# A change to a kernel

A Trainium2 kernel in Tile. Each change is traced through the code before it is run; then its result is given, and at the end why.

## The inputs

From the reference program:

~~~python
kernel_name = 'mk_hybrid_d2_jaxref_r8_1f246b'
~~~

The reference program's inputs, by name, type and shape:

~~~text
L0_attn_a_x: float32 [4, 1024, 128]
L0_attn_a_Wq: float32 [128, 1024]
L0_attn_a_Wk: float32 [128, 1024]
L0_attn_a_Wv: float32 [128, 1024]
L0_attn_a_Wo: float32 [1024, 128]
L0_attn_a_bo: float32 [128]
L0_attn_b_ln_w: float32 [128]
L0_attn_b_ln_b: float32 [128]
L0_attn_b_uv_w: float32 [640, 128]
L0_attn_b_uv_b: float32 [640]
L0_attn_b_gamma: float32 [2, 128]
L0_attn_b_beta: float32 [2, 128]
L0_attn_b_w: float32 [127]
L0_attn_b_o_w: float32 [128, 256]
L0_attn_b_o_b: float32 [128]
L0_ffn_Wr: float32 [128, 8]
L0_ffn_W1: float32 [8, 128, 512]
L0_ffn_b1: float32 [8, 512]
L0_ffn_W2: float32 [8, 512, 128]
L0_ffn_b2: float32 [8, 128]
L1_attn_a_ln_gamma: float32 [128]
L1_attn_a_ln_beta: float32 [128]
L1_attn_a_W_in: float32 [512, 128]
L1_attn_a_conv_w: float32 [256, 1, 4]
L1_attn_a_conv_b: float32 [256]
L1_attn_a_W_xproj: float32 [48, 256]
L1_attn_a_W_dt: float32 [256, 16]
L1_attn_a_b_dt: float32 [256]
L1_attn_a_A_log: float32 [256, 16]
L1_attn_a_D_param: float32 [256]
L1_attn_a_W_out: float32 [128, 256]
L1_attn_b_W_attn: float32 [128, 384]
L1_attn_b_b_attn: float32 [384]
L1_attn_b_W_proj: float32 [128, 128]
L1_attn_b_b_proj: float32 [128]
L1_ffn_w_gate: int32 [384, 128]
L1_ffn_w_up: int32 [384, 128]
L1_ffn_w_down: int32 [128, 384]
~~~

## The kernel

This version passes the check below. Parts that the changes do not touch are left out, as marked.

~~~python
import math
from contextlib import ExitStack
import numpy as np
import concourse.bass as bass
import concourse.tile as tile
from concourse import mybir
from concourse._compat import with_exitstack
from concourse.masks import make_identity
F32 = mybir.dt.float32
BF16 = mybir.dt.bfloat16
I32 = mybir.dt.int32
AF = mybir.ActivationFunctionType
ALU = mybir.AluOpType
AX = mybir.AxisListType
PSUM = bass.MemoryType.PSUM
DRAM = bass.MemoryType.DRAM
P = 128
B = 4
T = 1024
C = 128
NC = T // P
EPS = 1e-5
HEADS = 16
DH_A = 64
DH_B = 8
NEXP = 8
TOPK = 2
FF = 512
# ... lines 29 to 32 left out
D_STATE = 16
# ... lines 34 to 36 left out
MASKED = -3.0e38
SPAN = T - P
def _log1p():
    n = 10
    at = 0.5 + 0.5 * np.cos(np.pi * (np.arange(n) + 0.5) / n)
# ... lines 42 to 44 left out
class Kernel:
    def __init__(self, ctx: ExitStack, tc: tile.TileContext, ins: dict, out):
        self.tc, self.nc, self.ins, self.out = tc, tc.nc, ins, out
        nc = self.nc
        self.const = ctx.enter_context(tc.tile_pool(name="const", bufs=1))
        self.dram = ctx.enter_context(tc.tile_pool(name="dram", bufs=1, space=DRAM))
        self.small = ctx.enter_context(tc.tile_pool(name="small", bufs=3))
# ... lines 52 to 57 left out
        self.ident = self.const.tile([P, P], F32, name="ident")
# ... lines 59 to 62 left out
    def load(self, pool, name, shape=None, src=None, dtype=F32, engine=None):
        ap = self.ins[name] if src is None else src
        t = pool.tile(list(shape or ap.shape), dtype, name="w_" + name)
        (engine or self.nc.sync).dma_start(t, ap)
        return t
    def broadcast_row(self, pool, name, width):
        t = pool.tile([P, width], F32, name="row_" + name)
        self.nc.sync.dma_start(t, self.ins[name].rearrange("(o n) -> o n", o=1).to_broadcast([P, width]))
        return t
    def evacuate(self, out, in_):
# ... lines 73 to 75 left out
        else:
            self.nc.scalar.copy(out, in_)
    def normalize(self, out, in_, n=NC):
# ... lines 79 to 86 left out
        nc.scalar.activation(rstd, mv[:, :, 1], AF.Sqrt, bias=self.eps)
        nc.vector.reciprocal(rstd, rstd)
        for c in range(n):
            nc.vector.tensor_scalar(
                out[:, c, :], in_[:, c, :], mv[:, c, 0:1], rstd[:, c : c + 1], ALU.subtract, ALU.mult
            )
    def transposed(self, psum, out, in_, weight=None, bias=None):
        nc = self.nc
        for h in range(2):
            pt = psum.tile([P, 512], F32, tag="pt", name="pt")
            for c in range(4):
                nc.tensor.transpose(pt[:, c * P : (c + 1) * P], in_[:, h * 4 + c, :], self.ident)
            dst = out[:, h * 512 : (h + 1) * 512]
            if weight is None:
                self.evacuate(dst, pt)
            else:
                nc.vector.tensor_scalar(dst, pt, weight, bias, ALU.mult, ALU.add)
    def xb(self, b):
        return self.x[:, b * NC : (b + 1) * NC, :]
class Causal:
    def __init__(self, k: Kernel, ctx: ExitStack):
        self.k = k
        tc, nc = k.tc, k.nc
        self.ps_s = ctx.enter_context(tc.tile_pool(name="ps_s", bufs=2, space=PSUM))
        self.ps_t = ctx.enter_context(tc.tile_pool(name="ps_t", bufs=2, space=PSUM))
        self.ps_o = ctx.enter_context(tc.tile_pool(name="ps_o", bufs=2, space=PSUM))
        self.sb = ctx.enter_context(tc.tile_pool(name="causal", bufs=2))
        one = ctx.enter_context(tc.tile_pool(name="causal1", bufs=1))
        self.ident_b = one.tile([P, P], BF16, name="ident_b")
        make_identity(nc, self.ident_b)
        self.mask = one.tile([P, P], BF16, name="mask")
        nc.gpsimd.memset(self.mask, 0.0)
        nc.gpsimd.affine_select(
            out=self.mask, in_=self.mask, compare_op=ALU.is_ge, fill=MASKED, base=0,
            pattern=[[-1, P]], channel_multiplier=1,
        )
        self.queue = []
    def scores(self, it):
        nc = self.k.nc
        q, kk, ib = it["q"], it["k"], it["ib"]
        width = (ib + 1) * P
        s = self.ps_s.tile([P, 1024], F32, tag="s", name="s")
        for lo in range(0, width, 512):
            hi = min(lo + 512, width)
            nc.tensor.matmul(
                s[:, lo:hi], q[:, ib * P : (ib + 1) * P], kk[:, lo:hi], start=True, stop=hi < width
            )
        nc.tensor.matmul(s[:, width - P : width], self.ident_b, self.mask, start=False, stop=True)
        top = self.k.small.tile([P, 1], F32, tag="top", name="top")
        nc.vector.tensor_reduce(top, s[:, :width], AX.X, ALU.max, negate=True)
        p = self.sb.tile([P, 1024], F32, tag="p", name="p")
        nc.scalar.activation(
            p[:, :width], s[:, :width], AF.Exp, bias=top, accum_out=it["sums"][:, ib : ib + 1]
        )
        it["p"] = p
    def turn(self, it):
        nc = self.k.nc
        width = (it["ib"] + 1) * P
        pt = self.sb.tile([P, 1024], F32, tag="pt", name="pt_sb")
        for lo in range(0, width, 512):
            hi = min(lo + 512, width)
            ps = self.ps_t.tile([P, 512], F32, tag="pt", name="ps")
            for c in range(lo, hi, P):
                nc.tensor.transpose(ps[:, c - lo : c - lo + P], it["p"][:, c : c + P], self.k.ident)
            self.k.evacuate(pt[:, lo:hi], ps[:, : hi - lo])
        it["pt"] = pt
    def values(self, it):
        nc = self.k.nc
        ib, o = it["ib"], it["o"]
        for jb in range(ib + 1):
            nc.tensor.matmul(
                o[:, ib, :], it["pt"][:, jb * P : (jb + 1) * P], it["v"](jb), start=jb == 0, stop=jb == ib
            )
        if ib == NC - 1:
            r = self.k.small.tile([P, NC], F32, tag="rsum", name="rsum")
            nc.vector.reciprocal(r, it["sums"])
            nc.vector.tensor_tensor(
                it["out"], o, r.unsqueeze(2).to_broadcast([P, NC, o.shape[2]]), ALU.mult
            )
            if it["then"] is not None:
                it["then"]()
    def step(self, it=None):
        self.queue.append(it)
        n = len(self.queue)
        if it is not None:
            self.scores(it)
        if n >= 2 and self.queue[n - 2] is not None:
            self.turn(self.queue[n - 2])
        if n >= 3 and self.queue[n - 3] is not None:
            self.values(self.queue[n - 3])
            self.queue[n - 3] = None
    def head(self, q, kk, v, d, out, then=None, between=None):
        sums = self.k.small.tile([P, NC], F32, tag="sums", name="sums")
        o = self.ps_o.tile([P, NC, d], F32, tag="o", name="o")
        for ib in range(NC):
            self.step(dict(q=q, k=kk, v=v, ib=ib, sums=sums, o=o, out=out, then=then))
            if between is not None and ib == 3:
                between()
    def flush(self):
        self.step()
# ... lines 187 to 202 stand in the diff
            scale = 1.0 / math.sqrt(DH_A)
            NP = HEADS // 2
            seq = {}
            def prepare(b):
                xl = one.tile([P, NC, C], F32, tag="xl", name="xl")
                k.normalize(xl, k.xb(b))
                xt = sb.tile([P, T], F32, tag="xt", name="xt")
                k.transposed(att.ps_t, xt, xl)
                nc.gpsimd.tensor_tensor(
                    k.xb(b), k.xb(b), bo.unsqueeze(1).to_broadcast([P, NC, C]), ALU.add
                )
                seq[b] = dict(xt=xt, ot=one.tile([P, NP, T], F32, tag="ot", name="ot"))
            def project(b, g):
                xt = seq[b]["xt"]
                cols = slice(g * P, (g + 1) * P)
                qt = sb.tile([P, T], F32, tag="qt", name="qt")
                kt = sb.tile([P, T], F32, tag="kt", name="kt")
                vv = sb.tile([P, NC, P], F32, tag="vv", name="vv")
                for h in range(2):
                    half = slice(h * 512, (h + 1) * 512)
                    ps = att.ps_t.tile([P, 512], F32, tag="pt", name="ps")
                    nc.tensor.matmul(ps, wq[:, cols], xt[:, half], start=True, stop=True)
                    nc.scalar.mul(qt[:, half], ps, scale)
                    ps = att.ps_t.tile([P, 512], F32, tag="pt", name="ps")
                    nc.tensor.matmul(ps, wk[:, cols], xt[:, half], start=True, stop=True)
                    nc.vector.tensor_copy(kt[:, half], ps)
                    ps = att.ps_t.tile([P, 512], F32, tag="pt", name="ps")
                    for c in range(4):
                        j = h * 4 + c
                        nc.tensor.matmul(
                            ps[:, c * P : (c + 1) * P], xt[:, j * P : (j + 1) * P], wv[:, cols],
# ... lines 234 to 236 left out
                return qt, kt, vv
            def turned_out(b, g, o):
                k.transposed(att.ps_t, seq[b]["ot"][:, g, :], o)
                if g == NP - 1:
                    for c in range(NC):
                        ps = att.ps_t.tile([P, 512], F32, tag="pt", name="ps")
                        for f in range(NP):
                            nc.tensor.matmul(
                                ps[:, :C], seq[b]["ot"][:, f, c * P : (c + 1) * P], wo[:, f, :],
                                start=f == 0, stop=f == NP - 1,
                            )
                        xc = k.x[:, b * NC + c, :]
                        nc.vector.tensor_tensor(xc, ps[:, :C], xc, ALU.add)
            pairs = [(b, g) for b in range(B) for g in range(NP)]
            projected = {}
            def ahead(n):
                if n < len(pairs):
                    b, g = pairs[n]
                    if g == 0:
                        prepare(b)
                    projected[n] = project(b, g)
            ahead(0)
            for n, (b, g) in enumerate(pairs):
                qt, kt, vv = projected.pop(n)
                o = sb.tile([P, NC, P], F32, tag="o", name="o_pair")
                for h in range(2):
                    rows = slice(h * DH_A, (h + 1) * DH_A)
                    att.head(
                        qt[rows, :], kt[rows, :], lambda jb, vv=vv, rows=rows: vv[:, jb, rows], DH_A,
                        o[:, :, rows],
                        then=(lambda b=b, g=g, o=o: turned_out(b, g, o)) if h == 1 else None,
                        between=(lambda n=n: ahead(n + 1)) if h == 1 else None,
                    )
            att.flush()
class Mixture:
    def __init__(self, k: Kernel):
        self.k, nc, w = k, k.nc, k.const
        self.wr = k.load(w, "Wr")
        self.w1 = k.load(w, "W1", [P, NEXP, FF], k.ins["W1"].rearrange("e c h -> c e h"))
        self.w2 = k.load(
            w, "W2", [P, NEXP, FF // P, C], k.ins["W2"].rearrange("e (g p) c -> p e g c", p=P)
        )
        self.b1 = k.load(w, "b1")
        self.b2 = k.broadcast_row(w, "b2", NEXP * C)
        self.rank = w.tile([P, NEXP], F32, name="rank")
        nc.gpsimd.iota(
            self.rank, [[-1, NEXP]], base=NEXP, channel_multiplier=0, allow_small_or_imprecise_dtypes=True
        )
        self.place = w.tile([P, CAP], F32, name="place")
        nc.gpsimd.iota(
            self.place, [[1, CAP]], base=0, channel_multiplier=0, allow_small_or_imprecise_dtypes=True
        )
        self.before = w.tile([P, P], F32, name="before")
        nc.gpsimd.memset(self.before, 1.0)
        nc.gpsimd.affine_select(
            out=self.before, in_=self.before, compare_op=ALU.is_gt, fill=0.0, base=0,
            pattern=[[1, P]], channel_multiplier=-1,
# ... lines 294 to 296 left out
    def __call__(self):
        k, tc, nc, ex = self.k, self.k.tc, self.k.nc, self
        NB = B * CAP
        with ExitStack() as ctx:
            one = ctx.enter_context(tc.tile_pool(name="m_one", bufs=1))
            sb = ctx.enter_context(tc.tile_pool(name="m_sb", bufs=2))
            dram = ctx.enter_context(tc.tile_pool(name="m_dram", bufs=1, space=DRAM))
            buf = one.tile([P, NEXP, B, CAP], F32, name="buf")
            rows = one.tile([P, B, NC, TOPK], I32, name="rows")
            share = one.tile([P, B, NC, TOPK], F32, name="share")
            y_rows = dram.tile([NEXP * NB, C], F32, name="y_rows")
            def route(b, xt, psum):
                lg = psum.tile([P, NC, NEXP], F32, tag="lg", name="lg")
                for c in range(NC):
                    nc.tensor.matmul(
                        lg[:, c, :], xt[:, c * P : (c + 1) * P], ex.wr, start=True, stop=True
                    )
                shape = [P, NC, NEXP]
                def wide(t):
                    return t.unsqueeze(2).to_broadcast(shape)
                def column(tag):
                    return k.small.tile([P, NC], F32, tag=tag, name=tag)
                top = column("top8")
                nc.vector.tensor_reduce(top, lg, AX.X, ALU.max)
                pr = sb.tile(shape, F32, tag="pr", name="pr")
                nc.vector.tensor_tensor(pr, lg, wide(top), ALU.subtract)
                nc.scalar.activation(pr, pr, AF.Exp)
# ... lines 324 to 327 left out
                hot, prob, first = [], [], []
# ... lines 329 to 360 left out
                for n in range(TOPK):
                    mine = sb.tile(shape, F32, tag="mine", name="mine")
                    nc.vector.tensor_tensor(mine, hot[n], pos, ALU.mult)
                    at = column(f"at{n}")
# ... lines 365 to 396 left out
            with tc.tile_pool(name="m_psum", bufs=2, space=PSUM) as psum, tc.tile_pool(
                name="m_acc", bufs=1, space=PSUM
            ) as accs:
                for b in range(B):
                    xl = sb.tile([P, NC, C], F32, tag="xl", name="xl")
                    k.normalize(xl, k.xb(b))
                    xt = sb.tile([P, T], F32, tag="xt", name="xt")
                    k.transposed(psum, xt, xl)
                    dispatch(b, xl, route(b, xt, psum), accs)
            with tc.tile_pool(name="m_ph", bufs=4, space=PSUM) as ps_h, tc.tile_pool(
                name="m_py", bufs=4, space=PSUM
            ) as ps_y:
                half = NB // 2
                for e in range(NEXP):
                    src = buf[:, e, :, :].rearrange("p b s -> p (b s)")
                    hid = sb.tile([P, FF // P, NB], F32, tag="hid", name="hid")
                    for g in range(FF // P):
                        for h in range(2):
# ... lines 415 to 419 left out
                            dst = hid[:, g, h * half : (h + 1) * half]
                            bias = ex.b1[:, e * (FF // P) + g : e * (FF // P) + g + 1]
# ... lines 422 to 427 left out
                        ps = ps_y.tile([P, C], F32, tag="py", name="py")
# ... lines 429 to 437 left out
                for b in range(B):
                    for c in range(NC):
                        xc = k.x[:, b * NC + c, :]
                        for n in range(TOPK):
                            got = sb.tile([P, C], F32, tag="got", name="got", bufs=8)
# ... lines 443 to 449 left out
class GatedAttention:
# ... lines 451 to 461 left out
        self.bias = self.relative_bias()
    def relative_bias(self):
# ... lines 464 to 467 left out
        with k.tc.tile_pool(name="rel", bufs=1) as pool:
            dram = k.dram.tile([P, pitch], F32, name="rel_rows")
            row = pool.tile([P, pitch], F32, name="rel_row")
# ... lines 471 to 477 left out
        bias = k.const.tile([P, T + SPAN], F32, name="rel_bias")
        nc.sync.dma_start(bias, bass.AP(dram.tensor, P - 1, [[pitch - 1, P], [1, T + SPAN]]))
        return bias
    def __call__(self):
        k, tc, nc = self.k, self.k.tc, self.k.nc
        uvw, uvb, uvb_v, ln, gb = self.uvw, self.uvb, self.uvb_v, self.ln, self.gb
        cos, sin, ow, ob, bias = self.cos, self.sin, self.ow, self.ob, self.bias
        with ExitStack() as ctx:
            one = ctx.enter_context(tc.tile_pool(name="g_one", bufs=1))
            sb = ctx.enter_context(tc.tile_pool(name="g_sb", bufs=2))
            ps_t = ctx.enter_context(tc.tile_pool(name="g_pt", bufs=2, space=PSUM))
            ps_s = ctx.enter_context(tc.tile_pool(name="g_ps", bufs=2, space=PSUM))
# ... lines 490 to 492 left out
            scale = 1.0 / math.sqrt(128)
            def prepare(b):
                xl = sb.tile([P, NC, C], F32, tag="xl", name="xl")
# ... lines 496 to 502 left out
                xt = sb.tile([P, T], F32, tag="xt", name="xt")
                k.transposed(ps_t, xt, xn, ln[:, 0:1], ln[:, 1:2])
                ut = one.tile([P, NE, T], F32, tag="ut", name="ut")
                base = one.tile([P, T], F32, tag="base", name="base")
                for g in (0, 1, 4):
                    for h in range(2):
                        half = slice(h * 512, (h + 1) * 512)
                        ps = ps_t.tile([P, 512], F32, tag="pt", name="ps")
# ... lines 511 to 513 left out
                        dst = base[:, half] if g == 4 else ut[:, g, half]
# ... lines 515 to 517 left out
                    ps = ps_t.tile([P, 2, E_GAU], F32, tag="pt", name="ps")
# ... lines 519 to 527 left out
                turned = []
# ... lines 529 to 540 left out
            def attend(b, ut, v, q, kk):
                gated = one.tile([P, NE, T], F32, tag="gated", name="gated")
                for h in range(2):
                    half = slice(h * 512, (h + 1) * 512)
                    acc = [ps_a.tile([P, 512], F32, tag=f"acc{e}", name="acc") for e in range(NE)]
                    waiting = None
                    def product(j, r, acc=acc):
                        for e in range(NE):
                            nc.tensor.matmul(
                                acc[e], v[:, j, e * P : (e + 1) * P], r, start=j == 0, stop=j == NC - 1
                            )
                    for j in range(NC):
                        ps = ps_s.tile([P, 512], F32, tag="s", name="ps")
                        nc.tensor.matmul(ps, kk[:, j * P : (j + 1) * P], q[:, half], start=True, stop=True)
                        r = sb.tile([P, 512], F32, tag="r", name="r", bufs=3)
                        y = h * 512 - j * P + SPAN
                        nc.vector.scalar_tensor_tensor(
                            r, ps, scale, bias[:, y : y + 512], ALU.mult, ALU.add
                        )
                        nc.scalar.activation(r, r, AF.Relu)
                        nc.scalar.activation(r, r, AF.Square)
                        if waiting is not None:
                            product(*waiting)
                        waiting = (j, r)
                    product(*waiting)
                    for e in range(NE):
                        nc.vector.tensor_tensor(gated[:, e, half], acc[e], ut[:, e, half], ALU.mult)
                for c in range(NC):
                    ps = ps_t.tile([P, 512], F32, tag="pt", name="ps")
                    for e in range(NE):
                        nc.tensor.matmul(
                            ps[:, :C], gated[:, e, c * P : (c + 1) * P], ow[:, e, :],
                            start=e == 0, stop=e == NE - 1,
                        )
                    xc = k.x[:, b * NC + c, :]
                    nc.vector.tensor_tensor(xc, ps[:, :C], xc, ALU.add)
            for b in range(B):
                attend(b, *prepare(b))
class StateSpace:
    def __init__(self, k: Kernel):
        self.k, nc, w = k, k.nc, k.const
        NG = self.NG = D_INNER // P
# ... lines 583 to 599 left out
        nc.scalar.activation(e, ps, AF.Abs, bias=bias)
        nc.scalar.activation(out, ps, AF.Relu, bias=bias)
        nc.scalar.activation(e, e, AF.Exp, scale=-1.0)
# ... lines 603 to 607 left out
    def __call__(self):
        k, tc, nc, NG = self.k, self.k.tc, self.k.nc, self.NG
        per = self.per
        with ExitStack() as ctx:
            one = ctx.enter_context(tc.tile_pool(name="s_one", bufs=1))
            sb = ctx.enter_context(tc.tile_pool(name="s_sb", bufs=2))
            ps_t = ctx.enter_context(tc.tile_pool(name="s_pt", bufs=2, space=PSUM))
# ... lines 615 to 617 left out
            def prepare(b):
                xl = one.tile([P, NC, C], F32, tag="xl", name="xl")
# ... lines 620 to 623 left out
                xt = one.tile([P, T], F32, tag="xt", name="xt")
# ... lines 625 to 631 left out
                        ps = ps_t.tile([P, 512], F32, tag="pt", name="ps")
# ... lines 633 to 653 left out
                for half in HALVES:
                    ps = ps_t.tile([P, 512], F32, tag="pt", name="ps")
# ... lines 656 to 660 left out
                delta = one.tile([P, NG, T], F32, tag="delta", name="delta")
                du = one.tile([P, NG, T], F32, tag="du", name="du")
                for half in HALVES:
                    for g in range(NG):
                        ps = ps_t.tile([P, 512], F32, tag="pt", name="ps")
# ... lines 666 to 671 left out
                        nc.gpsimd.tensor_tensor(du[:, g, half], delta[:, g, half], u[:, g, half], ALU.mult)
                return gate, u, proj, delta, du
            def on_all(tag, proj, row, half):
                ps = ps_b.tile([P, 512], F32, tag=tag, name=tag)
                n = proj.shape[0]
                nc.tensor.matmul(
                    ps, k.ident[:n, row : row + 1].to_broadcast([n, P]), proj[:, half], start=True, stop=True
                )
                return ps
            def scan(b, gate, u, proj, delta, du):
                last = sb.tile([P, NG, D_STATE], F32, tag="last", name="last")
                yt = one.tile([P, NG, T], F32, tag="yt", name="yt")
                for h, half in enumerate(HALVES):
                    acc = [ps_y.tile([P, 512], F32, tag=f"y{g}", name="acc") for g in range(NG)]
                    waiting = []
                    def add_up(acc=acc, waiting=waiting):
                        for n, g, hc in waiting:
                            nc.tensor.matmul(acc[g], k.ident, hc, start=n == 0, stop=n == D_STATE - 1)
                        waiting.clear()
                    for n in range(D_STATE):
# ... lines 692 to 694 left out
                        for g in range(NG):
                            decay = sb.tile([P, 512], F32, tag="decay", name="decay", bufs=3)
                            nc.scalar.activation(
                                decay, delta[:, g, half], AF.Exp, scale=self.a[:, g, n : n + 1]
                            )
                            fed = sb.tile([P, 512], F32, tag="fed", name="fed")
                            nc.vector.tensor_tensor(fed, du[:, g, half], bs, ALU.mult)
                            st = sb.tile([P, 512], F32, tag="st", name="st")
                            nc.vector.tensor_tensor_scan(
                                st, decay, fed, last[:, g, n : n + 1] if h else 0.0, ALU.mult, ALU.add
                            )
                            if not h:
                                nc.gpsimd.tensor_copy(last[:, g, n : n + 1], st[:, 511:512])
                            hc = sb.tile([P, 512], F32, tag="hc", name="hc", bufs=4)
                            nc.vector.tensor_tensor(hc, st, cs, ALU.mult)
                            waiting.append((n, g, hc))
                    add_up()
                    for g in range(NG):
                        y = yt[:, g, half]
                        nc.vector.scalar_tensor_tensor(
                            y, u[:, g, half], per[:, g, D_CONV + 2 : D_CONV + 3], acc[g], ALU.mult, ALU.add
                        )
                        nc.gpsimd.tensor_tensor(y, y, gate[:, g, half], ALU.mult)
                    for c in range(h * 4, h * 4 + 4):
                        ps = ps_t.tile([P, 512], F32, tag="pt", name="ps")
# ... lines 720 to 724 left out
                        xc = k.x[:, b * NC + c, :]
                        nc.vector.tensor_tensor(xc, ps[:, :C], xc, ALU.add)
            for b in range(B):
                scan(b, *prepare(b))
class GatedFFN:
    def __init__(self, k: Kernel):
        self.k, nc, w = k, k.nc, k.const
        NG = self.NG = HID // P
        self.gate = self.scaled("wgT", [P, HID], k.ins["wgT"])
        self.up = self.scaled("wuT", [P, HID], k.ins["wuT"])
        self.down = self.scaled("wdT", [P, NG, C], k.ins["wdT"].rearrange("(g p) c -> p g c", p=P))
    def scaled(self, name, shape, src):
        k = self.k
        with k.tc.tile_pool(name="int_" + name, bufs=1) as pool:
            whole = k.load(pool, name, shape, src, I32)
            t = k.const.tile(shape, F32, name="f_" + name)
            k.nc.vector.tensor_scalar(t, whole, float(np.float32(1.0 / 127.0)), None, ALU.mult)
        return t
    def __call__(self):
        k, tc, nc, NG = self.k, self.k.tc, self.k.nc, self.NG
        with ExitStack() as ctx:
            sb = ctx.enter_context(tc.tile_pool(name="f_sb", bufs=2))
            ps_t = ctx.enter_context(tc.tile_pool(name="f_pt", bufs=2, space=PSUM))
            ps_f = ctx.enter_context(tc.tile_pool(name="f_pf", bufs=2, space=PSUM))
            ps_o = ctx.enter_context(tc.tile_pool(name="f_po", bufs=2, space=PSUM))
            for b in range(B):
                xl = sb.tile([P, NC, C], F32, tag="xl", name="xl")
                k.normalize(xl, k.xb(b))
                xt = sb.tile([P, T], F32, tag="xt", name="xt")
                k.transposed(ps_t, xt, xl)
                for h in range(2):
                    half = slice(h * 512, (h + 1) * 512)
                    hid = sb.tile([P, NG, 512], F32, tag="hid", name="hid")
                    for g in range(NG):
                        cols = slice(g * P, (g + 1) * P)
                        pg = ps_f.tile([P, 512], F32, tag="gate", name="pg")
                        nc.tensor.matmul(pg, self.gate[:, cols], xt[:, half], start=True, stop=True)
                        pu = ps_f.tile([P, 512], F32, tag="up", name="pu")
                        nc.tensor.matmul(pu, self.up[:, cols], xt[:, half], start=True, stop=True)
                        nc.scalar.activation(hid[:, g, :], pg, AF.Silu)
                        nc.vector.tensor_tensor(hid[:, g, :], hid[:, g, :], pu, ALU.mult)
                    for c in range(4):
                        ps = ps_o.tile([P, C], F32, tag="o", name="ps")
                        for g in range(NG):
                            nc.tensor.matmul(
                                ps, hid[:, g, c * P : (c + 1) * P], self.down[:, g, :],
                                start=g == 0, stop=g == NG - 1,
                            )
# ... lines 773 to 869 stand in the diff
@with_exitstack
def kernel_body(ctx: ExitStack, tc: tile.TileContext, ins: dict, out: bass.AP):
    k = Kernel(ctx, tc, ins, out)
    made = {layer: layer(k) for layer in dict.fromkeys(LAYERS)}
    for layer in LAYERS:
        made[layer]()
    for b in range(B):
        tc.nc.sync.dma_start(
            out[b * T : (b + 1) * T, :].rearrange("(c p) d -> p c d", p=P), k.xb(b)
        )
def rope_tables():
    half = C // 2
    freq = (10000.0 ** (np.arange(half) / half)).astype(np.float32)
    angle = (freq[:, None] * np.arange(T, dtype=np.float32)[None, :]).astype(np.float64)
    cos, sin = np.cos(angle).astype(np.float32), np.sin(angle).astype(np.float32)
    return np.concatenate([cos, cos]), np.concatenate([-sin, sin])
def head_rotation():
    theta = np.float32(1.0) / np.float32(10000.0) ** (np.arange(0, DH_B, 2, dtype=np.float32) / DH_B)
    angle = np.arange(HEADS, dtype=np.float32)[:, None] * theta[None, :]
    cos, sin = np.cos(angle).reshape(-1), np.sin(angle).reshape(-1)
    even, odd = np.arange(0, C, 2), np.arange(1, C, 2)
    rot = np.zeros((C, C), np.float32)
    rot[even, even], rot[odd, even] = cos, -sin
    rot[odd, odd], rot[even, odd] = cos, sin
    return rot
def laid_out(i: dict) -> dict:
    f = np.ascontiguousarray
    cos, sin = rope_tables()
    return {
        "x": f(i["L0_attn_a_x"].reshape(B * T, C)),
        "Wq": f(i["L0_attn_a_Wq"]),
        "Wk": f(i["L0_attn_a_Wk"]),
        "Wv": f(i["L0_attn_a_Wv"]),
        "Wo": f(i["L0_attn_a_Wo"]),
        "bo": f(i["L0_attn_a_bo"]),
# ... lines 905 to 910 left out
        "uvb": f(i["L0_attn_b_uv_b"].reshape(-1, P).T),
        "uvb_v": f(i["L0_attn_b_uv_b"][E_GAU : 2 * E_GAU]),
        "ln_g": f(np.stack([i["L0_attn_b_ln_w"], i["L0_attn_b_ln_b"]], 1)),
        "gb": f(np.stack([i["L0_attn_b_gamma"], i["L0_attn_b_beta"]], 1).reshape(-1, P).T),
        "owT": f(i["L0_attn_b_o_w"].T),
        "ob": f(i["L0_attn_b_o_b"]),
        "w_back": f(i["L0_attn_b_w"][::-1]),
        "cosT": cos,
        "sinT": sin,
        "ln_s": f(np.stack([i["L1_attn_a_ln_gamma"], i["L1_attn_a_ln_beta"]], 1)),
        "winT": f(i["L1_attn_a_W_in"].T),
        "channels": f(
            np.concatenate(
                [
                    i["L1_attn_a_conv_w"][:, 0, :],
                    i["L1_attn_a_conv_b"][:, None],
                    i["L1_attn_a_b_dt"][:, None],
                    i["L1_attn_a_D_param"][:, None],
                    i["L1_attn_a_A_log"],
                ],
                1,
            )
        ),
        "wxT": f(i["L1_attn_a_W_xproj"].T),
        "wdtT": f(i["L1_attn_a_W_dt"].T),
        "woutT": f(i["L1_attn_a_W_out"].T),
        "WqbT": f(i["L1_attn_b_W_attn"][:, :C].T),
# ... lines 938 to 944 stand in the diff
        "bproj": f(i["L1_attn_b_b_proj"]),
        "wgT": f(i["L1_ffn_w_gate"].T),
        "wuT": f(i["L1_ffn_w_up"].T),
        "wdT": f(i["L1_ffn_w_down"].T),
    }
def build(arrays):
    import concourse.bacc as bacc
    nc = bacc.Bacc("TRN2", target_bir_lowering=False, num_devices=1)
    ins = {
        n: nc.dram_tensor(f"in_{n}_dram", a.shape, mybir.dt.from_np(a.dtype), kind="ExternalInput").ap()
        for n, a in arrays.items()
    }
    out = nc.dram_tensor("out_0_dram", (B * T, C), F32, kind="ExternalOutput").ap()
    with tile.TileContext(nc) as tc:
        kernel_body(tc, ins, out)
    return nc
def kernel(**inputs):
    from concourse.bass_utils import run_bass_kernel_spmd
    arrays = laid_out({n: np.asarray(a) for n, a in inputs.items()})
    nc = build(arrays)
    r = run_bass_kernel_spmd(nc, [{f"in_{n}_dram": a for n, a in arrays.items()}], core_ids=[0])
    return r.results[0]["out_0_dram"].reshape(B, T, C)
~~~

## The check

Each version is built for the chip and then run in the instruction-level simulator with its race detector on. The run must end, and the outputs must be finite and agree with the reference within bounds. A version can fail by a data race, a semaphore race, a deadlock, NaN or inf, wrong values, a read of memory that it has not written, or a refusal by the build. The simulator fills memory that was never written with NaN and refuses most reads of bytes that still belong to an earlier tile. Tile gives a tile its slot at its first write; tiles of one tag take their slots in the order in which the code first writes them, while other ready work may be reordered; a deadlock over slots is found when the kernel is built.

## Change 1, to the kernel above

~~~diff
--- before.py
+++ after.py
@@ -187,16 +187,14 @@
         self.step()
 class AttentionA:
     def __init__(self, k: Kernel):
-        self.k, w = k, k.const
-        self.wq = k.load(w, "Wq")
-        self.wk = k.load(w, "Wk")
-        self.wv = k.load(w, "Wv")
-        self.wo = k.load(w, "Wo", [P, NC, C], k.ins["Wo"].rearrange("(g p) c -> p g c", p=P))
-        self.bo = k.broadcast_row(w, "bo", C)
+        self.k = k
     def __call__(self):
         k, tc, nc = self.k, self.k.tc, self.k.nc
-        wq, wk, wv, wo, bo = self.wq, self.wk, self.wv, self.wo, self.bo
         with ExitStack() as ctx:
+            w = ctx.enter_context(tc.tile_pool(name="a_w", bufs=1))
+            wq, wk, wv = k.load(w, "Wq"), k.load(w, "Wk"), k.load(w, "Wv")
+            wo = k.load(w, "Wo", [P, NC, C], k.ins["Wo"].rearrange("(g p) c -> p g c", p=P))
+            bo = k.broadcast_row(w, "bo", C)
             att = Causal(k, ctx)
             sb = ctx.enter_context(tc.tile_pool(name="a_sb", bufs=2))
             one = ctx.enter_context(tc.tile_pool(name="a_one", bufs=1))
@@ -773,97 +771,232 @@
                         xc = k.x[:, b * NC + h * 4 + c, :]
                         nc.vector.tensor_tensor(xc, ps, xc, ALU.add)
 class AttentionB:
+    G = 4
+    NS = 3
+    ROWS = NS * NS * DH_B
+    FULL = ROWS + NS
+    VW = 32
     def __init__(self, k: Kernel):
         self.k, w = k, k.const
         self.wq_t = k.load(w, "WqbT")
         self.wk_t = k.load(w, "WkbT")
         self.wv = k.load(w, "Wvb")
         self.rot = k.load(w, "rot")
-        self.heads = k.load(w, "heads")
         self.b_qk = k.load(w, "bqk")
         self.b_v = k.broadcast_row(w, "bv", C)
         self.wp = k.load(w, "Wproj")
         self.bp = k.broadcast_row(w, "bproj", C)
     def __call__(self):
         k, tc, nc = self.k, self.k.tc, self.k.nc
+        G, NS, ROWS, FULL, VW = self.G, self.NS, self.ROWS, self.FULL, self.VW
+        NGR = HEADS // G
         with ExitStack() as ctx:
-            att = Causal(k, ctx)
+            one = ctx.enter_context(tc.tile_pool(name="b_one", bufs=1))
             sb = ctx.enter_context(tc.tile_pool(name="b_sb", bufs=2))
-            one = ctx.enter_context(tc.tile_pool(name="b_one", bufs=1))
+            ps_s = ctx.enter_context(tc.tile_pool(name="b_ps", bufs=2, space=PSUM))
+            ps_x = ctx.enter_context(tc.tile_pool(name="b_px", bufs=2, space=PSUM))
+            ps_o = ctx.enter_context(tc.tile_pool(name="b_po", bufs=1, space=PSUM))
+            ps_t = ctx.enter_context(tc.tile_pool(name="b_pt", bufs=1, space=PSUM))
+            parts = k.dram.tile([2, NS, P, T], BF16, name="b_parts")
             scale = 1.0 / math.sqrt(DH_B)
+            ident_b = one.tile([P, P], BF16, name="ident_b")
+            make_identity(nc, ident_b)
+            mask = one.tile([P, T], BF16, name="mask")
+            nc.gpsimd.memset(mask, 0.0)
+            nc.gpsimd.affine_select(
+                out=mask[:, T - P :], in_=mask[:, T - P :], compare_op=ALU.is_ge, fill=MASKED, base=0,
+                pattern=[[-1, P]], channel_multiplier=1,
+            )
+            q4 = [one.tile([P, G, T], BF16, name=f"q4_{n}") for n in range(2)]
+            k4 = [one.tile([P, G, T], BF16, name=f"k4_{n}") for n in range(2)]
+            vx = [one.tile([P, NC, HEADS, VW], F32, name=f"vx_{n}") for n in range(2)]
+            for n in range(2):
+                nc.vector.memset(k4[n][64:P], -1.0)
+                nc.gpsimd.memset(vx[n], 0.0)
+                nc.gpsimd.memset(vx[n][:, :, :, DH_B : DH_B + 1], 1.0)
             turned = []
             for n, src in enumerate((self.wq_t, self.wk_t)):
-                ps = att.ps_t.tile([P, C], F32, tag="pt", name="ps")
+                ps = ps_t.tile([P, C], F32, tag="pt", name="ps")
                 nc.tensor.matmul(ps, src, self.rot, start=True, stop=True)
                 w = one.tile([P, C], F32, name=f"w_turned{n}")
                 nc.vector.tensor_copy(w, ps)
                 turned.append(w)
-            wq, wk = turned
             bias = one.tile([P, 2], F32, name="b_turned")
-            ps = att.ps_t.tile([P, 2], F32, tag="pt", name="ps")
+            ps = ps_t.tile([P, 2], F32, tag="pt", name="ps")
             nc.tensor.matmul(ps, self.rot, self.b_qk, start=True, stop=True)
             nc.vector.tensor_copy(bias, ps)
-            seq = {}
+            outs = {}
             def prepare(b):
-                xl = sb.tile([P, NC, C], F32, tag="xl", name="xl")
+                xl = one.tile([P, NC, C], F32, tag="xl", name="xl")
                 k.normalize(xl, k.xb(b))
-                xt = sb.tile([P, T], F32, tag="xt", name="xt")
-                k.transposed(att.ps_t, xt, xl)
+                xt = one.tile([P, T], F32, tag="xt", name="xt")
+                k.transposed(ps_t, xt, xl)
                 nc.gpsimd.tensor_tensor(
                     k.xb(b), k.xb(b), self.bp.unsqueeze(1).to_broadcast([P, NC, C]), ALU.add
                 )
-                v = sb.tile([P, NC, C], F32, tag="v", name="v")
+                for m, w in enumerate(turned):
+                    full = one.tile([P, T], F32, tag="full", name="full")
+                    for h in range(2):
+                        half = slice(h * 512, (h + 1) * 512)
+                        ps = ps_t.tile([P, 512], F32, tag="pt", name="ps")
+                        nc.tensor.matmul(ps, w, xt[:, half], start=True, stop=True)
+                        if m == 0:
+                            nc.vector.tensor_scalar(full[:, half], ps, bias[:, 0:1], scale, ALU.add, ALU.mult)
+                        else:
+                            nc.scalar.activation(full[:, half], ps, AF.Identity, bias=bias[:, 1:2])
+                    for i in range(NS):
+                        part = sb.tile([P, T], BF16, tag="part", name="part")
+                        nc.gpsimd.tensor_copy(part, full)
+                        if i + 1 < NS:
+                            nc.gpsimd.tensor_tensor(full, full, part, ALU.subtract)
+                        nc.sync.dma_start(parts[m, i], part)
                 for h in range(2):
-                    ps = att.ps_t.tile([P, 4, C], F32, tag="pt", name="ps")
+                    ps = ps_t.tile([P, 4, C], F32, tag="pt", name="ps")
                     for c in range(4):
                         j = h * 4 + c
                         nc.tensor.matmul(
                             ps[:, c, :], xt[:, j * P : (j + 1) * P], self.wv, start=True, stop=True
                         )
+                    for c in range(4):
+                        nc.vector.tensor_tensor(
+                            vx[b % 2][:, h * 4 + c, :, :DH_B],
+                            ps[:, c, :].rearrange("p (n d) -> p n d", d=DH_B),
+                            self.b_v.rearrange("p (n d) -> p n d", d=DH_B), ALU.add,
+                        )
+                outs[b] = sb.tile([P, NC, C], F32, tag="o", name="o_all")
+            def load(at):
+                b, g = units[at]
+                if g == 0:
+                    prepare(b)
+                first = g * G * DH_B * T
+                for i in range(NS):
+                    for j in range(NS):
+                        row = (i * NS + j) * DH_B
+                        for dst, m, part in ((q4, 0, i), (k4, 1, j)):
+                            nc.sync.dma_start(
+                                dst[at % 2][row : row + DH_B],
+                                bass.AP(
+                                    parts.tensor, parts.offset + (m * NS + part) * P * T + first,
+                                    [[T, DH_B], [DH_B * T, G], [1, T]],
+                                ),
+                            )
+            def maxima(at):
+                qq, kk = q4[at % 2], k4[at % 2]
+                for hq in range(2):
+                    top = sb.tile([P, G, 4], F32, tag="top", name="top")
+                    for n in range(4):
+                        ib = hq * 4 + n
+                        width = (ib + 1) * P
+                        for a in range(G):
+                            s = ps_s.tile([P, T], F32, tag="s", name="s")
+                            for lo in range(0, width, 512):
+                                hi = min(lo + 512, width)
+                                nc.tensor.matmul(
+                                    s[:, lo:hi], qq[:ROWS, a, ib * P : (ib + 1) * P], kk[:ROWS, a, lo:hi],
+                                    start=True, stop=True,
+                                )
+                            masked = sb.tile([P, T], BF16, tag="masked", name="masked")
+                            nc.vector.tensor_tensor_reduce(
+                                masked[:, :width], s[:, :width], mask[:, T - width :], 1.0, -3.4e38,
+                                ALU.add, ALU.max, top[:, a, n : n + 1],
+                            )
+                            yield ib + 1
+                    split = sb.tile([P, NS, G, 4], BF16, tag="split", name="split")
+                    rest = sb.tile([P, G, 4], F32, tag="rest", name="rest")
+                    nc.gpsimd.tensor_copy(split[:, 0], top)
+                    nc.gpsimd.tensor_tensor(rest, top, split[:, 0], ALU.subtract)
+                    nc.gpsimd.tensor_copy(split[:, 1], rest)
+                    nc.gpsimd.tensor_tensor(split[:, 2], rest, split[:, 1], ALU.subtract)
+                    ps = ps_t.tile([NS * G * 4, P], BF16, tag="pt", name="ps")
+                    nc.tensor.transpose(ps, split.rearrange("p s a n -> p (s a n)"), ident_b)
+                    rows = sb.tile([NS * G * 4, P], BF16, tag="rows", name="rows")
+                    nc.scalar.copy(rows, ps)
+                    for i in range(NS):
+                        nc.sync.dma_start(
+                            qq[ROWS + i : ROWS + i + 1, :, hq * 512 : (hq + 1) * 512].rearrange(
+                                "o a (n q) -> (o a) n q", q=P
+                            ),
+                            rows[i * G * 4 : (i + 1) * G * 4],
+                        )
+            def attend(at):
+                b, g = units[at]
+                qq, kk, v = q4[at % 2], k4[at % 2], vx[b % 2]
+                for hq in range(2):
+                    o = ps_o.tile([P, 512], F32, tag="o", name="o")
+                    last = hq * 4 + 3
+                    waiting = None
+                    def product(jb, lo, p, o=o, last=last):
+                        for a in range(G):
+                            nc.tensor.matmul(
+                                o[a * VW : (a + 1) * VW, lo:], v[:, jb, g * G + a, :], p[:, a, lo:],
+                                start=jb == 0, stop=jb == last,
+                            )
+                    for jb in range(last + 1):
+                        lo = max(0, jb * P - hq * 512)
+                        p = sb.tile([P, G, 512], F32, tag="p", name="p")
+                        for a in range(G):
+                            x = ps_x.tile([P, 512], F32, tag="x", name="x")
+                            nc.tensor.matmul(
+                                x[:, lo:], kk[:FULL, a, jb * P : (jb + 1) * P],
+                                qq[:FULL, a, hq * 512 + lo : (hq + 1) * 512], start=True, stop=True,
+                            )
+                            nc.scalar.activation(p[:, a, lo:], x[:, lo:], AF.Exp)
+                            yield (512 - lo) // P
+                        if jb >= hq * 4:
+                            nc.gpsimd.affine_select(
+                                out=p[:, :, lo : lo + P], in_=p[:, :, lo : lo + P], compare_op=ALU.is_ge,
+                                fill=0.0, base=0, pattern=[[0, G], [1, P]], channel_multiplier=-1,
+                            )
+                        if waiting is not None:
+                            product(*waiting)
+                        waiting = (jb, lo, p)
+                    product(*waiting)
+                    turned_o = sb.tile([P, 512], F32, tag="turned_o", name="turned_o")
+                    nc.scalar.copy(turned_o, o)
+                    ps = ps_t.tile([P, 4, G, VW], F32, tag="pt", name="ps")
+                    for c in range(4):
+                        nc.tensor.transpose(
+                            ps[:, c].rearrange("p a v -> p (a v)"), turned_o[:, c * P : (c + 1) * P], k.ident
+                        )
+                    r = sb.tile([P, 4, G], F32, tag="r", name="r")
+                    nc.vector.reciprocal(r, ps[:, :, :, DH_B])
+                    feats = slice(g * G * DH_B, (g + 1) * G * DH_B)
                     nc.vector.tensor_tensor(
-                        v[:, h * 4 : h * 4 + 4, :], ps, self.b_v.unsqueeze(1).to_broadcast([P, 4, C]), ALU.add
+                        outs[b][:, hq * 4 : hq * 4 + 4, feats].rearrange("p c (a d) -> p c a d", d=DH_B),
+                        ps[:, :, :, :DH_B], r.unsqueeze(3).to_broadcast([P, 4, G, DH_B]), ALU.mult,
                     )
-                qt = sb.tile([P, T], F32, tag="qt", name="qt")
-                kt = sb.tile([P, T], F32, tag="kt", name="kt")
+                if g == NGR - 1:
+                    finish(b)
+            def finish(b):
+                ot = one.tile([P, T], F32, tag="xt", name="ot")
+                k.transposed(ps_t, ot, outs.pop(b))
                 for h in range(2):
-                    half = slice(h * 512, (h + 1) * 512)
-                    ps = att.ps_t.tile([P, 512], F32, tag="pt", name="ps")
-                    nc.tensor.matmul(ps, wq, xt[:, half], start=True, stop=True)
-                    nc.vector.tensor_scalar(qt[:, half], ps, bias[:, 0:1], scale, ALU.add, ALU.mult)
-                    ps = att.ps_t.tile([P, 512], F32, tag="pt", name="ps")
-                    nc.tensor.matmul(ps, wk, xt[:, half], start=True, stop=True)
-                    nc.scalar.activation(kt[:, half], ps, AF.Identity, bias=bias[:, 1:2])
-                seq[b] = dict(q=qt, k=kt, v=v, o=sb.tile([P, NC, C], F32, tag="o", name="o_all"))
-            def query(b, n):
-                qh = sb.tile([P, T], F32, tag="qh", name="qh")
-                nc.gpsimd.tensor_scalar(qh, seq[b]["q"], self.heads[:, n : n + 1], None, ALU.mult)
-                return qh
-            def finish(b):
-                ot = sb.tile([P, T], F32, tag="ot", name="ot")
-                k.transposed(att.ps_t, ot, seq[b]["o"])
-                for c in range(NC):
-                    ps = att.ps_t.tile([P, 512], F32, tag="pt", name="ps")
-                    nc.tensor.matmul(ps[:, :C], ot[:, c * P : (c + 1) * P], self.wp, start=True, stop=True)
-                    xc = k.x[:, b * NC + c, :]
-                    nc.vector.tensor_tensor(xc, ps[:, :C], xc, ALU.add)
-            heads = [(b, n) for b in range(B) for n in range(HEADS)]
-            queries = {}
-            def ahead(at):
-                if at < len(heads):
-                    b, n = heads[at]
-                    if n == 0:
-                        prepare(b)
-                    queries[at] = query(b, n)
-            ahead(0)
-            for at, (b, n) in enumerate(heads):
-                feats = slice(n * DH_B, (n + 1) * DH_B)
-                att.head(
-                    queries.pop(at), seq[b]["k"], lambda jb, v=seq[b]["v"], feats=feats: v[:, jb, feats],
-                    DH_B, seq[b]["o"][:, :, feats],
-                    then=(lambda b=b: finish(b)) if n == HEADS - 1 else None,
-                    between=lambda at=at: ahead(at + 1),
-                )
-            att.flush()
+                    ps = ps_t.tile([P, 4, C], F32, tag="pt", name="ps")
+                    for c in range(4):
+                        at = (h * 4 + c) * P
+                        nc.tensor.matmul(ps[:, c, :], ot[:, at : at + P], self.wp, start=True, stop=True)
+                    xc = k.x[:, b * NC + h * 4 : b * NC + h * 4 + 4, :]
+                    nc.vector.tensor_tensor(xc, ps, xc, ALU.add)
+            units = [(b, g) for b in range(B) for g in range(NGR)]
+            load(0)
+            load(1)
+            for _ in maxima(0):
+                pass
+            for at in range(len(units)):
+                streams = [attend(at)]
+                if at + 1 < len(units):
+                    streams.append(maxima(at + 1))
+                done = [0] * len(streams)
+                live = list(range(len(streams)))
+                while live:
+                    n = min(live, key=lambda n: done[n])
+                    got = next(streams[n], None)
+                    if got is None:
+                        live.remove(n)
+                    else:
+                        done[n] += got
+                if at + 2 < len(units):
+                    load(at + 2)
 LAYERS = [
     AttentionA, Mixture, GatedAttention, Mixture, StateSpace, GatedFFN, AttentionB, GatedFFN,
 ]
@@ -938,7 +1071,6 @@
         "WkbT": f(i["L1_attn_b_W_attn"][:, C : 2 * C].T),
         "Wvb": f(i["L1_attn_b_W_attn"][:, 2 * C :]),
         "rot": head_rotation(),
-        "heads": np.repeat(np.eye(HEADS, dtype=np.float32), DH_B, axis=0),
         "bqk": f(i["L1_attn_b_b_attn"][: 2 * C].reshape(2, C).T),
         "bv": f(i["L1_attn_b_b_attn"][2 * C :]),
         "Wproj": f(i["L1_attn_b_W_proj"]),
~~~

### Trace

1. The diff, in order.
   - `AttentionA` weights move from `k.const` to a call-local pool `a_w`.
   - `AttentionB` drops `heads` and `Causal`. It gains pools `b_ps`, `b_px`, `b_po`, `b_pt` and a DRAM tile `parts`.
   - Setup writes `mask`, `k4`, `vx` and allocates `q4`.
   - `prepare` splits q and k into three BF16 parts and sends them to DRAM. `load` gathers them into 72 rows.
   - `maxima` finds row maxima and puts them in rows 72..74.
   - `attend` forms transposed scores, products and normalisation. `finish` projects.
   - The driver interleaves two generators. The host input `heads` goes.

2. AttentionA. `w` opens inside the call, and `wq, wk, wv, wo, bo` keep the names that `prepare`, `project` and `turned_out` read. `load` and `broadcast_row` write them by DMA before the first reader in program order. The names in the pool differ, so no slot is shared. The old `self.wq` fields have no reader left. This closes.

3. PSUM. `b_ps` holds 2 × [128,1024] F32 = 2 × 4096 B = 4 banks. `b_px` takes 2, `b_po` 1 and `b_pt` 1, giving 8 banks exactly. Each `s` matmul covers at most 512 columns, so one bank each. It fits.

4. SBUF in bytes for AttentionB.
   - `b_one`: 256 + 2048 + 16384 (q4) + 16384 (k4) + 32768 (vx) + 1024 + 32 + 3 × 4096 = 81184.
   - `b_sb`, per buffer: 2048 + 4096 + 64 + 2048 + 96 + 64 + 256 + 8192 + 2048 + 64 = 18976, twice 37952. Together 119136 B, about 116.3 KiB.
   - With about 208 KiB usable (the Trainium skill's SBUF page), 91.7 KiB remains for `const` and `small`. Visible constants are x at 16, W1 and W2 at 32, b2 at 4, cos and sin at 8, rel_bias at 7.5 KiB and smaller weights.
   - HID, CAP and several loads are left out, so the total cannot be formed. A rough total is near 90 KiB, and the moved 16.5 KiB of AttentionA weights is what makes room. No overflow is shown, but the margin is thin.

5. Who writes the 75 contraction rows? `load` rows are `(i*3+j)*8`: 0, 8, ..., 64, ending at 72. q part i meets k part j, so all nine products sum. `memset(k4[n][64:P], -1.0)` starts at partition 64. The DMAs overwrite 64..71 and leave 72..74 at -1. q4 rows 72..74 come only from `maxima`, which itself reads `[:ROWS]`. `attend` reads `[:FULL]` after `maxima` of the same unit: unit 0 is drained before the loop, and unit at+1 finishes in loop trip at. No unwritten row is read.

6. The DRAM gather: `first = g*32*T` and `[[T,8],[8T,4],[1,T]]` give feature `g*32 + a*8 + d`. Destination `[8,4,1024]` matches in shape. Are the write `parts[m, i]` and the later read through `bass.AP(parts.tensor, ...)` ordered? The relative bias builds the same kind of access on a DRAM tile's tensor, and Tile keeps history by tensor. For b=1, `prepare(1)` runs in `load(4)` after `load(3)`, so its rewrite of `parts` is a tracked WAR. This closes by Tile's tracking.

7. `maxima`. For hq=0, n=0, width is 128 and `mask[:, 896:]` is the triangle. For hq=1, n=3, width is 1024 and the whole mask applies, its triangle last. Scores stay in `s[:, :width]`, all written. BF16 holds -3.0e38, and the accumulator target `top` is F32. One PSUM input only. A slightly rounded maximum would cancel, since numerator and sum share it.

8. The split gives `[P, 48]` BF16. Its transpose is `[48,128]` BF16 in PSUM with unit step and even length, each element at its own place by the skill's PSUM page. Rows are s, a, n. `rows[i*16:(i+1)*16]` has 16 partitions × 128. The destination is one partition, viewed as `"(o a) n q"`, [4,4,128]. Element order agrees: a, then n, then q at `hq*512 + n*128`.

9. Is that destination view legal? Its dim o has size 1 and is merged with a, whose step is T=1024 elements, while the tile row is 4096 elements. The skill's DMA page says the DGE takes the partition from dim 0 only and applies later steps inside the row. Whether the view keeps the partition as its own dim is not printed, nor whether the [16,128] source is accepted against [4,4,128]. Element counts match at 2048. Neither refusal nor a wrong address follows from the printed lines, so this stays the open risk.

10. `attend`, hq=0: jb=0 has lo=0, jb=3 has lo=384. hq=1: jb 0..3 have lo=0, jb=7 has lo=384. Output is keys by queries, and rows 72..74 subtract the maximum. `affine_select` keeps q-k ≥ 0 on the diagonal block, which starts at lo. Earlier columns of `p` are neither written nor read. GpSimd works on SBUF only.

11. Products: head a writes partitions 32a..32a+31, one quadrant each, so four `start` flags in one bank clear different quadrants. At jb=0 all 512 columns are written; later trips add over `lo:`. The 32 stationary columns are all written: zeros, value 1.0 at column 8, features in 0..7. The copy of `o` therefore reads 128 written rows. The transpose puts the sum at `ps[:, c, a, 8]`, and `r` has shape [P,4,4], which broadcasts correctly.

12. Slots under interleaving. `pt` with one buffer is never held across a `yield`: `maxima` copies it to `rows` directly, and `attend` normalises directly. `o` and `p` belong to `attend` alone, and `s`, `top` and `masked` to `maxima` alone. For `p`, trip jb=2 needs trip 0's slot, and `product(0)` was issued in trip 1. No cycle forms.

13. Reuse over units. `load(2)` refills `q4[0]` after `attend(0)`. `load(4)` allocates `outs[1]` while `outs[0]` lives, with two buffers. `load(8)` comes after trip 6, long after `finish(0)` in trip 3, so `vx[0]` and the slot are free. Tag `xt` alternates between `prepare(1)`'s xt and `finish(0)`'s ot, in program order. The last trip, at=15, runs one stream and then `finish(3)`.

14. Weighing: addresses, quadrants, slots and shapes agree. The riskiest new access is the row DMA into q4 rows 72..74; its element order is closed by the `(a n) q` layout of `rows`, though its merged view leaves doubt, as does the space total. No fault is established, so the forecast is a pass with moderate confidence.

Verdict before the run: it passes the check (chance of passing: 66 in 100).

### Result

The version was refused by the build.

~~~text
ValueError: I-21663: neuron-cc cannot compile the DMA traced at kernel.py:915. Its destination access pattern on q4_0_21429 is [[1024, 4], [128, 4], [1, 128]] ([step, count] in elements, after Bass reshaped it to match the other side), starting at element 294912. Dim 0 has a step of 1024, but dim 0 on SB visits partitions, which are 4096 elements apart in this tensor. To stay inside one partition, make that partition dim 0 with a count of 1 and put the steps in later dims, for example tile[p : p + 1, :].rearrange("o (a b) -> o a b", b=...). To visit several partitions, step a multiple of 4096 elements, or issue one DMA for each step of dim 0.
  line 1097, in kernel: r = run_bass_kernel_spmd(nc, [{f"in_{n}_dram": a for n, a in arrays.items()}], core_ids=[0])
~~~

## Trying a fix

Step 9 named this view as the open risk. `(o a)` leads with a's step of 1024 and count 4, while partitions lie 4096 apart; 294912 is 72 × 4096. Both sides need dim 0 on partitions, so the 48 source partitions pass through DRAM into three rows.

~~~diff
--- before.py
+++ after.py
@@ -799,4 +799,5 @@
             ps_t = ctx.enter_context(tc.tile_pool(name="b_pt", bufs=1, space=PSUM))
             parts = k.dram.tile([2, NS, P, T], BF16, name="b_parts")
+            tops = k.dram.tile([2, NS * G * 4, P], BF16, name="b_tops")
             scale = 1.0 / math.sqrt(DH_B)
             ident_b = one.tile([P, P], BF16, name="ident_b")
@@ -912,11 +913,9 @@
                     rows = sb.tile([NS * G * 4, P], BF16, tag="rows", name="rows")
                     nc.scalar.copy(rows, ps)
-                    for i in range(NS):
-                        nc.sync.dma_start(
-                            qq[ROWS + i : ROWS + i + 1, :, hq * 512 : (hq + 1) * 512].rearrange(
-                                "o a (n q) -> (o a) n q", q=P
-                            ),
-                            rows[i * G * 4 : (i + 1) * G * 4],
-                        )
+                    nc.sync.dma_start(tops[hq], rows)
+                    nc.sync.dma_start(
+                        qq[ROWS:FULL, :, hq * 512 : (hq + 1) * 512],
+                        tops[hq].rearrange("(s a n) q -> s a (n q)", s=NS, a=G),
+                    )
             def attend(at):
                 b, g = units[at]
~~~

The store is [48,128] on both sides and the load [3,4,512] on both, with dim 0 of the SBUF side stepping whole partitions. The order s, a, n, q is kept, and Tile orders the load behind the store. `b_tops` takes DRAM only. The refusal came at line 1097, in `run_bass_kernel_spmd`, after `build` had traced `maxima`, `attend` and `finish`, so the values remain untested and could hide a second fault. Chance of passing: 74 in 100.

The patched version passed the check.

The run confirms that the build takes both new DMAs and that the values agree; it was not run on a chip. The patch cures the fault. It gives up the direct move from `rows` into `qq`: each half now makes a store to `tops[hq]` and a load that waits for it, and later units reuse that same DRAM space. The DMAs in `load` already keep partitions in dim 0.

## Why change 1 failed

The DMA page of the Trainium skill decides the case: the DGE takes the partition from dim 0 only and applies later steps inside that partition's row. A dim 0 that merges a one-partition dim with the head dim breaks this. Before the change no row maximum was moved by DMA: `Causal.scores` passed `top` to the exponential as `bias=top`, one value per partition.

On a chip. The build refuses this version, so no program exists and nothing reaches a chip.

The trace in hindsight. Step 9 stood on the fault and let it go. It had the head step, the length of the row and the rule for dim 0, and then said that whether the view "keeps the partition as its own dim is not printed". It is printed: `(o a)` makes `a` part of dim 0. Comparing the two numbers that the step already held would have shown that dim 0 does not step by partitions. The claim that no refusal followed from the printed lines was therefore false.

Step 14 then set the order of the elements in `rows` against this risk. That order, worked out correctly in step 8, says which value comes next, not whether the destination address pattern is legal.

Step 10 checked the diagonal `affine_select` but not what precedes it: on the diagonal block the exponential also runs over future keys, whose scores the row maximum from `maxima` does not bound. The fill of 0.0 then replaces those entries, and the patched version passed with this order of operations.

To carry over. When a DMA's SBUF view groups a one-partition dim with a free dim, as in `(o a)`, write out the [step, count] pairs and compare the dim-0 step with the tile's elements per partition. Matching counts and element order do not make the pattern legal.
